# A change to a kernel

A Trainium2 kernel in raw Bass. Each change is traced through the code before it is run; then its result is given, and at the end why.

## The inputs

From the reference program:

~~~python
kernel_name = 'mk_decoder_postln_d1_seqx_r4_041e54'
~~~

The reference program's inputs, by name, type and shape:

~~~text
x: float32 [64, 128, 256]
ctx_1024: float32 [64, 128, 256]
L0_attn_w_in: float32 [768, 256]
L0_attn_w_out: float32 [256, 256]
L0_xattn_Wq: float32 [256, 256]
L0_xattn_bq: float32 [256]
L0_xattn_Wk: float32 [256, 256]
L0_xattn_bk: float32 [256]
L0_xattn_Wv: float32 [256, 256]
L0_xattn_bv: float32 [256]
L0_xattn_Wo: float32 [256, 256]
L0_xattn_bo: float32 [256]
L0_ffn_Wr: float32 [256, 8]
L0_ffn_br: float32 [8]
L0_ffn_W1: float32 [8, 256, 1024]
L0_ffn_b1: float32 [8, 1024]
L0_ffn_W2: float32 [8, 1024, 256]
L0_ffn_b2: float32 [8, 256]
~~~

## The kernel

This version passes the check below. Parts that the changes do not touch are left out, as marked.

~~~python
import concourse.bass as bass
from concourse import mybir
from contextlib import ExitStack
FP32 = mybir.dt.float32
BF16 = mybir.dt.bfloat16
FP32R = mybir.dt.float32r
FP16 = mybir.dt.float16
ALU = mybir.AluOpType
ACT = mybir.ActivationFunctionType
AX = mybir.AxisListType.X
P = 128
D = 256
# ... lines 13 to 15 left out
G = NB * P
# ... lines 17 to 27 left out
def attention_layers(nc, layer_groups, x_in, x_turned, ctx_turned, x1, x2_outs, w_self, w_cross, consts, logits_inputs):
# ... lines 29 to 33 left out
    with ExitStack() as c:
        def sb(name, shape, dt=FP32):
            return c.enter_context(nc.sbuf_tensor(tag + name, shape, dt))
# ... lines 37 to 64 left out
        mv = sb("mv", [P, 2, 2, 2])
        rstd = sb("rstd", [P, 2, 2])
# ... lines 67 to 115 left out
        def _(sp):
            def load_turned(g):
# ... lines 118 to 120 left out
                first = g % layer_groups * G
                src = (ctx_turned if cross(g) else x_turned)[:, first:first + G]
                sp.dma_start(turned[:, g % 2], src.rearrange("(t p) n -> p t n", p=P)).then_inc(t_loaded[g % 2], 16)
            def load_x(g):
# ... lines 125 to 129 left out
                first = g % layer_groups * G
                sp.dma_start(x[:, g % XB], (x1 if cross(g) else x_in)[first:first + G, :].rearrange("(b p) n -> p b n", p=P)).then_inc(x_loaded[g % XB], 16)
            def store(u):
                sp.wait_ge(y_ready, u + 1)
                first = u % (2 * layer_groups) * 2 * P
                for x_out in (x2_outs if cross(u // 2) else [x1]):
                    sp.dma_start(x_out[first:first + 2 * P, :].rearrange("(b p) n -> p b n", p=P),
# ... lines 137 to 142 left out
            sp.dma_start(q_scale[0][:], consts["q_scale_self"]).then_inc(small_in, 16)
            sp.dma_start(ident[:], consts["ident"]).then_inc(ident_in, 16)
            sp.dma_start(stage[:, 0:896], consts["past_tabs"]).then_inc(table_in, 16)
            sp.dma_start(stage[:, 2560:2688], consts["rows32_causal"]).then_inc(table_in, 16)
            load_weight(2, "wv", vo_in)
            sp.dma_start(stage[:, 2048:2560], consts["sel32_causal"]).then_inc(sel_in, 16)
            load_turned(1)
            load_weight(3, "wo", vo_in)
            sp.dma_start(stage[:, 2688:3200], consts["sel32"]).then_inc(sel_in, 16)
# ... lines 152 to 156 left out
            sp.dma_start(q_scale[1][:], consts["q_scale_cross"]).then_inc(bias_in, 16)
# ... lines 158 to 161 left out
            def load_for_logits():
                sp.dma_start(logits_inputs["ident"][:], consts["ident"]).then_inc(logits_inputs["const_in"], 16)
                sp.dma_start(logits_inputs["wr"][:], consts["wr"].rearrange("(t p) n -> p t n", p=P)).then_inc(logits_inputs["const_in"], 16)
                sp.dma_start(logits_inputs["br"][:], consts["br_padded"].rearrange("(p a) -> p a", a=1)).then_inc(logits_inputs["const_in"], 16)
# ... lines 166 to 427 left out
        def _(act):
# ... lines 429 to 482 left out
            def normalise(u):
                act.wait_ge(shift_done, u + 1)
                for n in range(2):
                    ins = nc.scalar.activation(y[:, u % 4, n, :], y[:, u % 4, n, :], ACT.Identity,
                                               bias=shift[:, u % 2, n:n + 1], scale=rstd[:, u % 2, n:n + 1])
# ... lines 488 to 541 left out
        def _(dve):
# ... lines 543 to 606 left out
            def deviation(u):
# ... lines 608 to 616 left out
                for n in range(2):
                    ins = nc.vector.bn_aggr(mv[:, u % 2, n, :], stats[:, u % 2, n, :])
                ins.then_inc(stats_done, 1)
            def split_weights(first, last, signal, done):
                dve.wait_ge(signal, 32)
                for i in range(first, last):
# ... lines 623 to 625 left out
                for i in range(first, last):
# ... lines 627 to 681 left out
        def _(pool):
# ... lines 683 to 694 left out
            def inverse_deviation(u):
# ... lines 696 to 698 left out
                nc.gpsimd.tensor_scalar(shift[:, u % 2, :], mv[:, u % 2, :, 0], -1.0, None, ALU.mult)
                nc.gpsimd.tensor_scalar(rstd[:, u % 2, :], mv[:, u % 2, :, 1], EPS, None, ALU.add).then_inc(eps_done, 1)
                pool.wait_ge(eps_done, u + 2)
                nc.gpsimd.tensor_tensor(rstd[:, u % 2, :], rstd[:, u % 2, :], minus_half[:], ALU.pow).then_inc(rstd_done, 1)
                pool.wait_ge(rstd_done, u + 1)
                nc.gpsimd.tensor_tensor(shift[:, u % 2, :], shift[:, u % 2, :], rstd[:, u % 2, :], ALU.mult).then_inc(shift_done, 1)
# ... lines 705 to 735 left out
I16 = mybir.dt.int16
U16 = mybir.dt.uint16
I32 = mybir.dt.int32
E = 8
HID = 1024
HT = HID // P
HIGH_BITS = 14
LOW_BITS = 16
HIGH_STEPS = HIGH_BITS // 2
STEPS = (HIGH_BITS + LOW_BITS) // 2
def step_of(i):
    if i < HIGH_STEPS:
        return float(1 << (HIGH_BITS - 2 - 2 * i))
    return float(1 << (LOW_BITS - 2 - 2 * (i - HIGH_STEPS))) / (1 << LOW_BITS)
def half_unit(i):
    return 0.5 if i < HIGH_STEPS else 0.5 / (1 << LOW_BITS)
LOGIT_LOADS = 4
def inputs_of_logits(nc, c):
    inputs = {"ident": c.enter_context(nc.sbuf_tensor("lg_ident", [P, P], FP32)),
              "wr": c.enter_context(nc.sbuf_tensor("lg_wr", [P, HALVES, E], FP32)),
              "br": c.enter_context(nc.sbuf_tensor("lg_br", [2 * E, 1], FP32)),
              "x2": c.enter_context(nc.sbuf_tensor("lg_x2", [P, LOGIT_LOADS, NB, D], FP32)),
              "const_in": c.enter_context(nc.semaphore("lg_const_in")),
              "x_loaded": [c.enter_context(nc.semaphore(f"lg_x_loaded{i}")) for i in range(LOGIT_LOADS)]}
    return inputs
def logits_block(nc, tiles, rows_dram, sum_dram, inputs, picks, consts):
    groups = tiles // NB
    LOADS = LOGIT_LOADS
    QUARTER = tiles // (groups // NB)
# ... lines 765 to 771 stand in the diff
        cand = c.enter_context(nc.sbuf_tensor("lg_cand", [P, tiles, E], FP32))
        gm = c.enter_context(nc.sbuf_tensor("lg_gm", [P, tiles, E], FP32))
        runs = c.enter_context(nc.sbuf_tensor("lg_runs", [P, TJ, E, CH], FP32))
        col = c.enter_context(nc.sbuf_tensor("lg_col", [P, tiles], FP32))
        col2 = c.enter_context(nc.sbuf_tensor("lg_col2", [P, tiles], FP32))
# ... lines 777 to 782 stand in the diff
        lT = c.enter_context(nc.sbuf_tensor("lg_lT", [2 * E, 2, G], FP32))
        tb = [c.enter_context(nc.psum_tensor(f"lg_T{i}", [P, G], FP32)) for i in range(4)]
        lb = [c.enter_context(nc.psum_tensor(f"lg_L{i}", [2 * E, G], FP32)) for i in range(2)]
        bb = [c.enter_context(nc.psum_tensor(f"lg_B{i}", [P, NB, 2, E], FP32)) for i in range(2)]
        ident, wr, br, x2, const_in, x_loaded = (inputs[name] for name in ("ident", "wr", "br", "x2", "const_in", "x_loaded"))
        wr_ready = c.enter_context(nc.semaphore("lg_wr_ready"))
        zeroed = c.enter_context(nc.semaphore("lg_zeroed"))
        t_full = c.enter_context(nc.semaphore("lg_t_full"))
        a_copied = c.enter_context(nc.semaphore("lg_a_copied"))
        d_copied = c.enter_context(nc.semaphore("lg_d_copied"))
        l_full = c.enter_context(nc.semaphore("lg_l_full"))
        l_done = c.enter_context(nc.semaphore("lg_l_done"))
        b_full = c.enter_context(nc.semaphore("lg_b_full"))
        b_done = c.enter_context(nc.semaphore("lg_b_done"))
        differences = c.enter_context(nc.semaphore("lg_differences"))
        exps = c.enter_context(nc.semaphore("lg_exps"))
        dve_done = c.enter_context(nc.semaphore("lg_dve_done"))
        gates_made = c.enter_context(nc.semaphore("lg_gates_made"))
        runs_made = c.enter_context(nc.semaphore("lg_runs_made"))
# ... lines 802 to 808 stand in the diff
            for g in range(LOADS, groups):
# ... lines 810 to 816 stand in the diff
                             logits[:, k * QUARTER:(k + 1) * QUARTER, :]).then_inc(gates_stored, 16)
        @block.tensor
        def _(pe):
            pe.wait_ge(const_in, 48)
            pe.wait_ge(wr_ready, 1)
            def logits_of(g):
                pe.wait_ge(a_copied, 2 * g + 2)
                pe.wait_ge(d_copied, 2 * g + 2)
                if g >= 2:
                    pe.wait_ge(l_done, g - 1)
                for part in range(2):
                    for t in range(HALVES):
                        last = nc.tensor.matmul(lb[g % 2][:, :], wr_s[:, t, :, :].rearrange("p a e -> p (a e)"),
                                                xT[:, g % 2, part, t, :],
                                                start=(part == 0 and t == 0), stop=(part == 1 and t == HALVES - 1))
                last.then_inc(l_full, 1)
            def back(g):
                pe.wait_ge(l_done, g + 1)
                if g >= 2:
                    pe.wait_ge(b_done, g - 1)
# ... lines 837 to 858 left out
            pe.wait_ge(runs_made, tiles // QUARTER)
# ... lines 860 to 864 left out
        def _(act):
# ... lines 866 to 874 left out
            act.wait_ge(const_in, 48)
# ... lines 876 to 887 left out
            exponential(tiles // QUARTER - 1)
        @block.vector
        def _(dve):
            def take(g):
                dve.wait_ge(b_full, g + 1)
                nc.vector.tensor_reduce(logits[:, g * NB:(g + 1) * NB, :], bb[g % 2][:, :, :, :].rearrange("p n a e -> p n e a"),
                                        AX, ALU.add).then_inc(b_done, 1)
            n = [0]
            def link(ins):
                n[0] += 1
                ins.then_inc(dve_done, 1)
                dve.wait_ge(dve_done, n[0])
# ... lines 900 to 902 left out
            lower = iota8[:].unsqueeze(1).to_broadcast([P, QUARTER, E])
            def subtract_largest(k):
                ts = slice(k * QUARTER, (k + 1) * QUARTER)
                dve.wait_ge(b_done, (k + 1) * NB)
                link(v.tensor_reduce(col[:, ts], logits[:, ts], AX, ALU.max))
                v.tensor_tensor(pr[:, ts], logits[:, ts], wide(col[:, ts]), ALU.subtract).then_inc(differences, 1)
# ... lines 909 to 915 left out
            def choose(k, kth):
                ts = slice(k * QUARTER, (k + 1) * QUARTER)
                src, chosen = ((pr, first), (gm, second))[kth]
# ... lines 919 to 925 left out
            def keep_gates(k):
                ts = slice(k * QUARTER, (k + 1) * QUARTER)
                link(v.tensor_tensor(eq[:, ts], first[:, ts], second[:, ts], ALU.add))
                v.tensor_tensor(logits[:, ts], pr[:, ts], eq[:, ts], ALU.mult).then_inc(gates_made, 1)
                dve.wait_ge(gates_made, k + 1)
                for j in range(TJ):
                    ins = v.scalar_tensor_tensor(runs[:, j, :, k * QUARTER // TJ:(k + 1) * QUARTER // TJ],
                                                 eq[:, ts].rearrange("p (c j) e -> p j e c", j=TJ)[:, j], -1.0,
                                                 logits[:, ts].rearrange("p (c j) e -> p j e c", j=TJ)[:, j], ALU.add, ALU.add)
                ins.then_inc(runs_made, 1)
            nc.vector.memset(zero[:], 0.0)
            dve.wait_ge(const_in, 48)
            link(nc.vector.tensor_copy(wr_s[:, :, 0, :], wr[:]))
            nc.vector.tensor_tensor(wr_s[:, :, 1, :], wr[:], wr_s[:, :, 0, :].bitcast(FP32), ALU.subtract).then_inc(wr_ready, 1)
            for g in range(groups):
                for half in range(HALVES):
                    dve.wait_ge(a_copied, 2 * g + half + 1)
                    nc.vector.tensor_tensor(xT[:, g % 2, 1, half, :], tb[2 * (g % 2) + half][:, :],
                                            xT[:, g % 2, 0, half, :].bitcast(FP32), ALU.subtract).then_inc(d_copied, 1)
# ... lines 945 to 951 stand in the diff
                if k >= 1 and step == 1:
                    divide(k - 1)
                    choose(k - 1, 0)
                if k >= 1 and step == 2:
                    choose(k - 1, 1)
                    keep_gates(k - 1)
            take(groups - 2)
            take(groups - 1)
            k = tiles // QUARTER - 1
            subtract_largest(k)
            divide(k)
            choose(k, 0)
            choose(k, 1)
            keep_gates(k)
            dve.wait_ge(b_full, groups + 1)
            v.tensor_copy(gt[:], tb[0][:])
def route_block(nc, tiles, cap, picks, rows_dram, ids, sh, consts):
    LT = -(-cap // P)
    ROWS = E * LT
    dump = ROWS * P
    BATCH = 16
    PARTS = tiles // BATCH
# ... lines 974 to 984 stand in the diff
        def sem(name):
            return c.enter_context(nc.semaphore("rt_" + name))
        cand = sb("cand", [P, tiles, E])
        st = sb("slot_t", [P, tiles, E])
        col = sb("col", [P, tiles])
        same = sb("same", [P, P])
        before = sb("before", [P, P])
        ebase = sb("ebase", [P, 1])
        above = sb("above", [P, F])
        equal = sb("equal", [P, F])
        ones = sb("ones", [P, F])
        sc_a = sb("sc_a", [P, F])
        sc_e = sb("sc_e", [P, F])
        junk = sb("junk", [P, F])
        base = sb("base", [P, 1])
        tries = sb("tries", [P, 3])
        ahead = sb("ahead", [P, 3])
        third = sb("third", [P, STEPS, 3])
        passed = sb("passed", [P, 3])
        kept = sb("kept", [P, 1])
        high = sb("high", [P, F])
# ... lines 1006 to 1014 stand in the diff
        tot = sb("tot", [P, 2])
        off = sb("off", [P, 2])
        need = sb("need", [P, 1])
        slots = sb("slots", [P, Q], I32)
        places = sb("places", [P, 2, Q], I32)
        lane_h = sb("lane_h", [P, Q], FP16)
        row_h = sb("row_h", [P, Q], FP16)
        iota_row = sb("iota_row", [P, P])
        iota_h = sb("iota_h", [P, P], FP16)
        tag = sb("tag", [P, tiles])
        part_base = sb("part_base", [P, PARTS])
        dummy = sb("dummy", [P, 1])
        hit_lane = sb("hit_lane", [P, RING, BATCH, P], FP16)
        hit_row = sb("hit_row", [P, RING, BATCH, ROWS], FP16)
        tagged = sb("tagged", [P, RING, BATCH, ROWS], FP16)
        id_parts = sb("id_parts", [P, PARTS, ROWS])
        found = sb("found", [P, PARTS, ROWS])
        shifts = sb("shifts", [P, PARTS, ROWS])
        id_sum = sb("id_sum", [P, ROWS])
        hits = sb("hits", [P, ROWS])
        empty = sb("empty", [P, ROWS])
        xg, x_loaded, xT, chosen, gate, ident, T = (sh[name] for name in ("xg", "x_loaded", "xT", "chosen", "gate", "ident", "T"))
        weights = ((sh["w1_in"], sh["w1"][0], "w1"), (sh["w2_in"], sh["w2"][0], "w2"))
        cleared = sem("cleared")
        bi = c.enter_context(nc.psum_tensor("rt_I", [P, PARTS, ROWS], FP32))
        bt = c.enter_context(nc.psum_tensor("rt_T", [P, G], FP32))
        bc = c.enter_context(nc.psum_tensor("rt_C", [P, G], FP32))
        bn = [c.enter_context(nc.psum_tensor(f"rt_N{i}", [P, G], FP32)) for i in range(2)]
        const_in, dve_done, pe_done, total, tried, low_made = (
            sem(n) for n in ("const_in", "dve_done", "pe_done", "total", "tried", "low_made"))
        counted_dve, counted_act = (sem(n) for n in ("counted_dve", "counted_act"))
        ids_made = sem("ids_made")
        lanes_hit = sem("lanes_hit")
        rows_hit = sem("rows_hit")
        tags_made = sem("tags_made")
        dve_tags = sem("dve_tags")
        batch_done = sem("batch_done")
        routed = sem("routed")
        block = c.enter_context(nc.Block())
# ... lines 1054 to 1060 stand in the diff
            sp.dma_start(sh["b1"][:, 0], consts["b1"][0:1].rearrange("a (t p) -> p (a t)", p=P),
                         allow_slow_non_contiguous=True).then_inc(sh["small_in"], 16)
            sp.dma_start(sh["b2"][:, 0], consts["b2"][0:1].to_broadcast([P, D])).then_inc(sh["small_in"], 16)
            sp.dma_start(sh["mask"][:, 0], consts["expert_mask"][0:1].to_broadcast([P, E])).then_inc(sh["small_in"], 16)
            sp.wait_ge(gates_stored, 64)
            sp.wait_ge(ids_made, 2)
        @block.scalar
        def _(act):
# ... lines 1069 to 1074 stand in the diff
                    nc.scalar.activation(marks[:, 2, :], (high if i < HIGH_STEPS else key)[:], ACT.Sign, bias=tries[:, 2:3], scale=-1.0,
                                         accum_out=cnt[:, i % 2, 2:3]).then_inc(counted_act, 1)
            act.wait_ge(sh["w_in"], 32)
            for src, dst, _ in weights:
                nc.scalar.copy(dst[:, 0], src[:]).then_inc(sh["w_hi"], 1)
            for b in range(Q // BATCH):
                part, kth = divmod(b, 2)
                if b % DVE_TAGS == DVE_TAGS - 1:
                    continue
                act.wait_ge(rows_hit, b + 1)
                for k in range(BATCH):
                    t = part * BATCH + k
                    ins = nc.scalar.activation(tagged[:, b % RING, k, :], hit_row[:, b % RING, k, :], ACT.Copy, scale=tag[:, t:t + 1])
                ins.then_inc(tags_made, 1)
            for half in range(HALVES):
                act.wait_ge(sh["t_full"], half + 1)
# ... lines 1091 to 1104 stand in the diff
            pe.wait_ge(routed, 2)
            for j in range(TJ):
                last = nc.tensor.matmul(bt[:, j * P:(j + 1) * P], gt[:, j * P:(j + 1) * P], ident[:],
                                        start=True, stop=True, is_transpose=True)
            last.then_inc(pe_done, 1)
            for b in range(Q // BATCH):
                part, kth = divmod(b, 2)
                pe.wait_ge(lanes_hit, b + 1)
                pe.wait_ge(tags_made, b + 1 - (b + 1) // DVE_TAGS)
                if b % DVE_TAGS == DVE_TAGS - 1:
                    pe.wait_ge(dve_tags, (b + 1) // DVE_TAGS)
                for k in range(BATCH):
                    last = nc.tensor.matmul(bi[:, part, :], hit_lane[:, b % RING, k, :], tagged[:, b % RING, k, :],
                                            start=(b % 2 == 0 and k == 0), stop=(b % 2 == 1 and k == BATCH - 1))
                last.then_inc(batch_done, 1)
            pe.wait_ge(x_loaded[0], 16 * parts[0])
            for half in range(HALVES):
                for k, (off, n) in enumerate(tiles_of[0]):
                    last = nc.tensor.matmul(T[half][:, off:off + n], xg[0:n, 0, k, half * P:(half + 1) * P], ident[0:n, 0:n],
                                            start=True, stop=True, is_transpose=True)
                last.then_inc(sh["t_full"], 1)
        @block.vector
        def _(dve):
            n = [0]
            def link(ins):
                n[0] += 1
                ins.then_inc(dve_done, 1)
                dve.wait_ge(dve_done, n[0])
# ... lines 1133 to 1145 stand in the diff
                src = high if i < HIGH_STEPS else key
                for j in range(2):
                    with nc.allow_low_precision(reason="whole numbers up to 512"):
# ... lines 1149 to 1154 stand in the diff
                else:
                    link(v.scalar_tensor_tensor(base[:], kept[:], step_of(i - 1), base[:], ALU.mult, ALU.add))
                    if not final:
                        link(v.tensor_scalar(ahead[:], third[:, i + 1, :], base[:, 0:1], None, ALU.add))
                dve.wait_ge(total, i + 1)
                link(v.tensor_scalar(passed[:], bn[i % 2][:, 0:3], 0.0, 0.0, ALU.is_le, ALU.add, accum_out=kept[:]))
                if final:
                    link(v.scalar_tensor_tensor(base[:], kept[:], step_of(i), base[:], ALU.mult, ALU.add))
                else:
                    v.scalar_tensor_tensor(tries[:], kept[:].to_broadcast([P, 3]), step_of(i), ahead[:], ALU.mult, ALU.add).then_inc(tried, 1)
                    dve.wait_ge(tried, i + 2)
            for i in range(HIGH_STEPS):
                try_bits(i)
            v.tensor_copy(tries[:], third[:, HIGH_STEPS, :])
            dve.wait_ge(low_made, 1)
            v.scalar_tensor_tensor(key[:], high[:], base[:, 0:1], low[:], ALU.subtract, ALU.add).then_inc(tried, 1)
            dve.wait_ge(tried, HIGH_STEPS + 1)
# ... lines 1172 to 1177 stand in the diff
            link(v.tensor_tensor_scan(sc_e[:], ones[:], equal[:], 0.0, ALU.mult, ALU.add))
            v.tensor_copy(tot[:, 0:1], sc_a[:, F - 1:F])
            link(v.tensor_copy(tot[:, 1:2], sc_e[:, F - 1:F]))
            v.memset(junk[:, 0:1], 0.0).then_inc(routed, 1)
            dve.wait_ge(pe_done, 1)
            link(v.tensor_copy(off[:], bc[:, 4:6]))
            link(v.tensor_scalar(need[:], bc[:, 6:7], -1.0, float(cap), ALU.mult, ALU.add))
            link(v.scalar_tensor_tensor(sc_e[:], sc_e[:], off[:, 1:2], equal[:], ALU.add, ALU.subtract))
            link(v.scalar_tensor_tensor(sc_a[:], sc_a[:], off[:, 0:1], above[:], ALU.add, ALU.subtract))
            link(v.scalar_tensor_tensor(equal[:], sc_e[:], need[:, 0:1], equal[:], ALU.is_lt, ALU.mult))
            link(v.scalar_tensor_tensor(sc_a[:], sc_e[:], need[:, 0:1], sc_a[:], ALU.min, ALU.add))
            link(v.tensor_tensor(equal[:], equal[:], above[:], ALU.add))
            v.scalar_tensor_tensor(gt[:], sc_a[:], ebase[:, 0:1], equal[:], ALU.add, ALU.mult).then_inc(routed, 1)
            dve.wait_ge(pe_done, 2)
            for j in range(TJ):
                ins = v.tensor_copy(st[:].rearrange(by_run, j=TJ)[:, j], bt[:].rearrange("p (j e c) -> p j e c", j=TJ, e=E)[:, j])
            link(ins)
            for kth, picked in enumerate((first, second)):
                link(v.tensor_tensor(cand[:], picked[:], st[:], ALU.mult))
                link(v.tensor_reduce(col[:], cand[:], AX, ALU.add))
                link(v.tensor_scalar(slots[:, kth * tiles:(kth + 1) * tiles], col[:], float(dump), None, ALU.add))
            v.tensor_scalar(places[:, 0, :], slots[:], P - 1, None, ALU.bitwise_and)
            v.tensor_copy(iota_h[:], iota_row[:])
# ... lines 1201 to 1203 left out
            for b in range(Q // BATCH):
                part, kth = divmod(b, 2)
                qs = slice(kth * tiles + part * BATCH, kth * tiles + (part + 1) * BATCH)
# ... lines 1207 to 1219 left out
            for first_row, end_row in ((0, LT), (LT, ROWS)):
# ... lines 1221 to 1224 left out
                link(v.tensor_tensor(shifts[:, :, rs], found[:, :, rs],
                                     part_base[:].unsqueeze(2).to_broadcast([P, PARTS, end_row - first_row]), ALU.mult))
                v.tensor_scalar(empty[:, rs], hits[:, rs], 0.0, dummy[:, 0:1], ALU.is_equal, ALU.mult)
                link(v.tensor_tensor(id_parts[:, :, rs], id_parts[:, :, rs], shifts[:, :, rs], ALU.add))
                link(v.tensor_reduce(id_sum[:, rs], id_parts[:, :, rs].rearrange("p a r -> p r a"), AX, ALU.add))
                v.tensor_tensor(ids[:].rearrange("p e b -> p (e b)")[:, rs], id_sum[:, rs], empty[:, rs], ALU.add).then_inc(ids_made, 1)
            for k, (src, dst, _) in enumerate(weights):
                dve.wait_ge(sh["w_hi"], k + 1)
                v.tensor_tensor(dst[:, 1], src[:], dst[:, 0].bitcast(FP32), ALU.subtract).then_inc(sh["w_lo"], 1)
            dve.wait_ge(sh["small_in"], 48)
            dve.wait_ge(x_loaded[0], 16 * parts[0])
            v.tensor_tensor(chosen[:, 0:parts[0], :], xg[:, 0, 0:parts[0], D:D + E],
                            sh["mask"][:, 0, :].unsqueeze(1).to_broadcast([P, parts[0], E]), ALU.mult).then_inc(sh["chosen_ready"], 1)
            dve.wait_ge(sh["chosen_ready"], 1)
            v.tensor_reduce(gate[:, 0, 0:parts[0]], chosen[:, 0:parts[0], :], AX, ALU.add).then_inc(sh["gate_ready"], 1)
            for half in range(HALVES):
                dve.wait_ge(sh["x_hi"], half + 1)
                v.tensor_tensor(xT[:, 0, 1, half, :widths[0]], T[half][:, 0:widths[0]],
                                xT[:, 0, 0, half, :widths[0]].bitcast(FP32), ALU.subtract).then_inc(sh["x_lo"], 1)
# ... lines 1244 to 1257 stand in the diff
                for b, (_, n) in enumerate(tiles_of[s]):
                    at = starts[s] + b
                    nc.gpsimd.indirect_dma_start(xg[0:n, s, b, :], None, rows_dram,
                                                 bass.IndirectOffsetOnAxis(ap=ids[0:n, 0, at:at + 1], axis=0),
                                                 bounds_check=rows_dram.shape[0] - 1).then_inc(x_loaded[s], 16)
XG = 4
NC_CHUNKS = 3
AHEAD = XG - 1
ROUTED = 2
ACT_EARLY = (0, 1)
POOL_GROUPS = (2, 3)
DVE_GROUPS = (14, 15)
OWN_AFTER = (6, 9)
SPARE = 2
def chunks_of(cap):
    LT = -(-cap // P)
    NC = NC_CHUNKS
    used = cap + cap % 2
    parts = [LT // NC] * (NC - 1) + [LT - (NC - 1) * (LT // NC)]
# ... lines 1277 to 1280 left out
def shared_by_route_and_experts(nc, c, cap):
    _, _, _, widths, _ = chunks_of(cap)
    W = max(widths)
    def sb(name, shape, dt=FP32):
        return c.enter_context(nc.sbuf_tensor("ex_" + name, shape, dt))
# ... lines 1286 to 1304 left out
def experts_block(nc, tiles, cap, rows_dram, ids, sh, sum_dram, out_dram, w, consts):
    LT = -(-cap // P)
    NC, parts, starts, widths, tiles_of = chunks_of(cap)
    W = max(widths)
    UP = 4
    HR = 4
    assert LT % 2 == 0 and W <= G
    with ExitStack() as c:
        def sb(name, shape, dt=FP32):
            return c.enter_context(nc.sbuf_tensor("ex_" + name, shape, dt))
        def sem(name):
            return c.enter_context(nc.semaphore("ex_" + name))
        w1_in, w2_in, w_in = sh["w1_in"], sh["w2_in"], sh["w_in"]
        w1 = [sh["w1"][0], sb("w1_odd", [P, 2, HALVES, HID], FP32R)]
        w2 = [sh["w2"][0], sb("w2_odd", [P, 2, HT, D], FP32R)]
        b1, b2, mask, xg, x_loaded, xT, chosen, gate, ident, T = (
            sh[name] for name in ("b1", "b2", "mask", "xg", "x_loaded", "xT", "chosen", "gate", "ident", "T"))
        small_in, t_full, x_hi, x_lo, gate_ready, chosen_ready, w_hi, w_lo = (
            sh[name] for name in ("small_in", "t_full", "x_hi", "x_lo", "gate_ready", "chosen_ready", "w_hi", "w_lo"))
        h = sb("h", [P, HR, W])
        hT = sb("hT", [P, 2, 2, HT, W], FP32R)
        raw = sb("raw", [P, NB, D])
        o = sb("o", [P, 2, NB, D])
# ... lines 1328 to 1334 stand in the diff
        spaces = [flat[:, k * NB * D:(k + 1) * NB * D].rearrange("p (b n) -> p b n", b=NB)
                  for flat in (w1_in[:].rearrange("p t n -> p (t n)"), w2_in[:].rearrange("p t n -> p (t n)")) for k in range(2)]
        spaces += [o[:, k] for k in range(2)] + [spare[:, k] for k in range(SPARE)]
        U = [c.enter_context(nc.psum_tensor(f"ex_U{i}", [P, G], FP32)) for i in range(UP)]
        Dn = [c.enter_context(nc.psum_tensor(f"ex_D{i}", [P, D], FP32)) for i in range(2)]
        u_full = sem("u_full")
        u_done = sem("u_done")
        h_lo = sem("h_lo")
        d_full = sem("d_full")
        d_done = sem("d_done")
        o_ready = sem("o_ready")
        added = [sem(f"added{i}") for i in range(2)]
        bulk_in = [sem(f"bulk_in{i}") for i in range(len(spaces))]
        again = groups - len(spaces)
        early_stored = [sem(f"early_stored{g}") for g in range(again)]
        late_stored = sem("late_stored")
        own_in = [sem(f"own_in{ch}") for ch in range(NC)]
        bulk_stats, bulk_rates, bulk_made_act, bulk_made_pool, bulk_made_dve = (
            sem(n) for n in ("bulk_stats", "bulk_rates", "bulk_made_act", "bulk_made_pool", "bulk_made_dve"))
        act_groups = [g for g in range(groups) if g not in POOL_GROUPS and g not in DVE_GROUPS]
# ... lines 1355 to 1373 left out
        def tiles_before(e, ch):
            return e * LT + starts[ch]
# ... lines 1376 to 1381 left out
        def own_at(ch):
            return tiles + starts[ch]
# ... lines 1384 to 1390 left out
        def _(sp):
# ... lines 1392 to 1395 left out
            def load_small(e, j):
# ... lines 1397 to 1400 left out
                sp.dma_start(mask[:, j], consts["expert_mask"][ix].to_broadcast([P, E])).then_inc(small_in, 16)
            def body(e, j, ch):
# ... lines 1403 to 1410 left out
                if ch == 1:
                    if isinstance(e, int) and e == 0:
                        sp.wait_ge(small_in, 48)
                    else:
                        sp.wait_ge(o_ready, LT * e)
# ... lines 1416 to 1434 left out
        def _(pe):
# ... lines 1436 to 1444 left out
            def up(e, j, ch, first=0, last_m=HT):
# ... lines 1446 to 1450 left out
                for m in range(first, last_m):
# ... lines 1452 to 1486 left out
        def _(act):
# ... lines 1488 to 1494 left out
            def round_w(e, j, which):
                if which == 0:
                    act.wait_ge(w_in, 32 * (e + 1))
                    if not (isinstance(e, int) and e < 2):
                        act.wait_ge(d_full, LT * (e - 1))
                src, dst = ((w1_in, w1), (w2_in, w2))[which]
                nc.scalar.copy(dst[j][:, 0], src[:]).then_inc(w_hi, 1)
# ... lines 1502 to 1524 left out
            def normalise_bulk(g):
                act.wait_ge(bulk_rates, g + 1)
                for b in range(NB):
                    t = g * NB + b
                    ins = nc.scalar.activation(space(g)[:, b, :], space(g)[:, b, :], ACT.Identity,
                                               bias=shift[:, t:t + 1], scale=rstd[:, t:t + 1])
                ins.then_inc(bulk_made_act, 1)
            pairwise(act, body)
            def normalise_own(ch):
                act.wait_ge(own_rates, ch + 1)
                for b, (_, n) in enumerate(tiles_of[ch]):
                    at = own_at(ch) + b
                    ins = nc.scalar.activation(total_rows(ch, b, n), total_rows(ch, b, n), ACT.Identity,
                                               bias=shift[0:n, at:at + 1], scale=rstd[0:n, at:at + 1])
# ... lines 1539 to 1547 left out
        def _(dve):
# ... lines 1549 to 1568 left out
            def rest_w(e, j, which):
                dve.wait_ge(w_hi, 2 * e + which + 1)
                src, dst = ((w1_in, w1), (w2_in, w2))[which]
                nc.vector.tensor_tensor(dst[j][:, 1], src[:], dst[j][:, 0].bitcast(FP32), ALU.subtract).then_inc(w_lo, 1)
            def rest_h(e, j, ch, first=0, last=HT):
                s = e * NC + ch
                n = widths[ch]
                for m in range(first, last):
# ... lines 1577 to 1579 left out
            def bulk_statistics(first, last):
                for t in range(first, last):
# ... lines 1582 to 1585 left out
                    if b == NB - 1:
                        ins.then_inc(tile_stats, 1)
                        dve.wait_ge(tile_stats, g + 1)
                        for u in range(g * NB, t + 1):
                            ins = nc.vector.bn_aggr(mv[:, u, :], stats[:, u, :])
                        ins.then_inc(bulk_stats, 1)
            def own_statistics(ch):
# ... lines 1593 to 1595 left out
                for b, (_, n) in enumerate(tiles_of[ch]):
                    dve.wait_ge(own_stats, starts[ch] + b + 1 + ch)
                    ins = nc.vector.bn_aggr(mv[0:n, own_at(ch) + b, :], stats[0:n, own_at(ch) + b, :])
# ... lines 1599 to 1613 left out
            def normalise_bulk(g):
                dve.wait_ge(bulk_rates, g + 1)
                for b in range(NB):
                    t = g * NB + b
                    ins = nc.vector.tensor_scalar(space(g)[:, b, :], space(g)[:, b, :], rstd[:, t:t + 1], shift[:, t:t + 1], ALU.mult, ALU.add)
# ... lines 1619 to 1633 left out
            def body(e, j, ch):
                nx = shifted(e, j, ch, 1)
                if e == E - 1:
# ... lines 1637 to 1649 left out
                    else:
# ... lines 1651 to 1655 left out
                        take_own(2, (38, 38), ((38, 42), (42, 46), (46, 50), (50, tiles)))
# ... lines 1657 to 1674 left out
            nc.vector.memset(mv[:, tiles + LT - 1, :], 0.0)
            pairwise(dve, body)
        @block.gpsimd
        def _(pool):
# ... lines 1679 to 1723 left out
            def rates(first, n, done):
                ts = slice(first, first + n)
                nc.gpsimd.tensor_scalar(shift[:, ts], mv[:, ts, 0], -1.0, None, ALU.mult)
                nc.gpsimd.tensor_scalar(rstd[:, ts], mv[:, ts, 1], EPS, None, ALU.add).then_inc(rate_chain, 1)
                pool.wait_ge(rate_chain, links[0] + 1)
                nc.gpsimd.tensor_tensor(rstd[:, ts], rstd[:, ts], minus_half[:, 0:n], ALU.pow).then_inc(rate_chain, 1)
                pool.wait_ge(rate_chain, links[0] + 2)
                links[0] += 2
                nc.gpsimd.tensor_tensor(shift[:, ts], shift[:, ts], rstd[:, ts], ALU.mult).then_inc(done, 1)
# ... lines 1733 to 1735 left out
            for g in range(groups):
                pool.wait_ge(bulk_stats, g + 1)
                rates(g * NB, NB, bulk_rates)
                if g in POOL_GROUPS:
                    pool.wait_ge(bulk_rates, g + 1)
                    for b in range(NB):
                        t = g * NB + b
                        ins = nc.gpsimd.tensor_scalar(space(g)[:, b, :], space(g)[:, b, :], rstd[:, t:t + 1], shift[:, t:t + 1],
# ... lines 1744 to 1753 left out
            for g in range(again):
                pool.wait_ge(early_stored[g], 16)
            pool.wait_ge(late_stored, 16 * (groups - again))
            for ch in range(NC):
                pool.wait_ge(own_made, ch + 1)
                for b, (_, n) in enumerate(tiles_of[ch]):
                    at = starts[ch] + b
                    nc.gpsimd.indirect_dma_start(out_dram, bass.IndirectOffsetOnAxis(ap=ids[0:n, E - 1, at:at + 1], axis=0),
                                                 total_rows(ch, b, n), None, bounds_check=out_dram.shape[0] - 1).then_inc(own_stored, 16)
            pool.wait_ge(own_stored, 16 * LT)
def decoder_layer(nc, ins, out):
    tokens = ins["x"].shape[0]
    cap = -(-tokens * 12 // (10 * E))
    groups = tokens // G
    x1 = nc.dram_tensor("x1", [tokens, D], FP32, kind="Internal").ap()
    rows = nc.dram_tensor("rows", [tokens + P, D + E], FP32, kind="Internal").ap()
    total = nc.dram_tensor("total", [tokens + P, D], FP32, kind="Internal").ap()
    with ExitStack() as c:
        picks = {"logits": c.enter_context(nc.sbuf_tensor("logits", [P, tokens // P, E], FP32)),
# ... lines 1773 to 1778 stand in the diff
            attention_layers(nc, groups, ins["x"], ins["x_turned"], ins["ctx_turned"], x1, [rows[:, 0:D], total],
                             {k: ins["attn_" + k] for k in ("wq", "wk", "wv", "wo")},
                             {k: ins["xattn_" + k] for k in ("wq", "wk", "wv", "wo", "bq", "bk", "bv", "bo")}, ins, inputs)
            logits_block(nc, tokens // P, rows, total, inputs, picks, ins)
        moe(nc, tokens, cap, ins, rows, total, out, picks)
def moe(nc, tokens, cap, ins, rows, total, out, picks):
    tiles = tokens // P
    with ExitStack() as c:
        ids = c.enter_context(nc.sbuf_tensor("ids", [P, E, -(-cap // P)], I32))
        sh = shared_by_route_and_experts(nc, c, cap)
        route_block(nc, tiles, cap, picks, rows, ids, sh, ins)
        experts_block(nc, tiles, cap, rows, ids, sh, total, out, {k: ins[k] for k in ("w1", "w2", "b1", "b2")}, ins)
def tables(tokens):
    import numpy as np
    cap = -(-tokens * 12 // (10 * E))
    pos = np.arange(P)
    slopes = (2.0 ** (-8.0 / H * (np.arange(H, dtype=np.float32) + 1.0))).astype(np.float32)
    lane = pos % 32
    span = 6
# ... lines 1798 to 1836 left out
    same = (pos[:, None] // ch == pos[None, :] // ch).astype(np.float32)
    before = same * (pos[:, None] < pos[None, :])
    slots = -(-cap // P) * P
    ebase = (pos // ch * slots - E * slots).astype(np.float32).reshape(P, 1)
    limits = np.zeros((P, 3), np.float32)
    for j, most in enumerate((tokens - cap, tokens - cap, tokens - 2 * cap)):
        limits[0, j] = np.float16(-most)
        limits[1, j] = -most - limits[0, j]
    iota8 = np.tile(np.arange(E, dtype=np.float32) - E, (P, 1))
    return {"ident": np.eye(P, dtype=np.float32), "sel32": sel.reshape(P, G),
            "sel32_causal": sel_causal.reshape(P, G), "rows32": np.zeros((P, P), np.float32), "rows32_causal": rows_causal,
            "q_scale_self": own * DK ** -0.5, "q_scale_cross": own,
            "past_tabs": past_tabs.astype(np.float32), "same_expert": same,
            "before": before.astype(np.float32), "ebase": ebase, "iota8": iota8.astype(np.float32),
            "iota_row": np.tile(np.arange(P, dtype=np.float32), (P, 1)), "tag": (np.arange(tokens // P)[None, :] % 16 * P + pos[:, None] + 1).astype(np.float32),
            "limits": limits, "part_base": np.tile(np.arange(tokens // P // 16, dtype=np.float32) * 16 * P - 1, (P, 1)),
            "dummy_row": (tokens + pos).astype(np.float32).reshape(P, 1), "expert_mask": np.eye(E, dtype=np.float32)}
# ... lines 1854 to 1871 left out
    ins, feed = {}, {}
# ... lines 1873 to 1875 left out
        ins[name] = nc.dram_tensor("in_" + name, v.shape, _mybir.dt.from_np(v.dtype), kind="ExternalInput").ap()
# ... lines 1877 to 1880 left out
~~~

## The check

Each version is built for the chip and then run in the instruction-level simulator with its race detector on. The run must end, and the outputs must be finite and agree with the reference within bounds. A version can fail by a data race, a semaphore race, a deadlock, NaN or inf, wrong values, a read of memory that it has not written, or a refusal by the build. The simulator fills memory that was never written with NaN and refuses most reads of bytes that still belong to an earlier tile. The race detector takes semaphore waits and drains, with what follows from them, as order. Queue order serves between TensorE's matmuls and transposes, except in the row-tile case below; on another engine it does not order a compute instruction's write after an earlier compute instruction's read, whatever the distance. It also counts as data races, when nothing orders them, two engines on one PSUM bank and 32-partition quadrant, reads included; two matmuls from different row tiles of one tiling mode into one bank and quadrant; and two Pool instructions in which different Q7 cores both read or both write the same 16 partitions, the cores being counted from each operand's start partition. A wait on an engine's compute instruction covers its earlier compute instructions. Most reads of SBUF or PSUM bytes last written under another tensor's name are refused, padding included.

## Change 1, to the kernel above

~~~diff
--- before.py
+++ after.py
@@ -765,7 +765,8 @@
     CH = P // E
     F = tiles * P // CH
     TJ = F // P
-    logits, first, second, gt, gates_stored = (picks[name] for name in ("logits", "first", "second", "gt", "gates_stored"))
+    logits, first, second, gt, same_h, limits_h, gates_stored = (
+        picks[name] for name in ("logits", "first", "second", "gt", "same_h", "limits_h", "gates_stored"))
     with ExitStack() as c:
         pr = c.enter_context(nc.sbuf_tensor("lg_probs", [P, tiles, E], FP32))
         eq = c.enter_context(nc.sbuf_tensor("lg_eq", [P, tiles, E], FP32))
@@ -777,6 +778,8 @@
         gates = c.enter_context(nc.sbuf_tensor("lg_gates", [P, 2, tiles], FP32))
         iota8 = c.enter_context(nc.sbuf_tensor("lg_iota8", [P, E], FP32))
         warm = c.enter_context(nc.sbuf_tensor("lg_warm", [P, 1], FP32))
+        same = c.enter_context(nc.sbuf_tensor("lg_same", [P, P], FP32))
+        limits = c.enter_context(nc.sbuf_tensor("lg_limits", [P, 3], FP32))
         wr_s = c.enter_context(nc.sbuf_tensor("lg_wr_s", [P, HALVES, 2, E], FP32R))
         zero = c.enter_context(nc.sbuf_tensor("lg_zero", [P, D + E], FP32))
         xT = c.enter_context(nc.sbuf_tensor("lg_xT", [P, 2, 2, HALVES, G], FP32R))
@@ -802,7 +805,8 @@
         block = c.enter_context(nc.Block())
         @block.sync
         def _(sp):
-            sp.dma_start(iota8[:], consts["iota8"]).then_inc(zeroed, 16)
+            for dst, name in ((iota8, "iota8"), (same, "same_expert"), (limits, "limits")):
+                sp.dma_start(dst[:], consts[name]).then_inc(zeroed, 16)
             sp.wait_ge(wr_ready, 1)
             sp.dma_start(rows_dram[groups * G:groups * G + P, :], zero[:]).then_inc(zeroed, 16)
             sp.dma_start(sum_dram[groups * G:groups * G + P, :], zero[:, 0:D]).then_inc(zeroed, 16)
@@ -810,7 +814,7 @@
                 sp.wait_ge(t_full, g - LOADS + 1)
                 sp.dma_start(x2[:, g % LOADS], rows_dram[g * G:(g + 1) * G, 0:D]
                              .rearrange("(b p) n -> p b n", p=P)).then_inc(x_loaded[g % LOADS], 16)
-            sp.wait_ge(zeroed, 48)
+            sp.wait_ge(zeroed, 80)
             for k in range(tiles // QUARTER):
                 sp.wait_ge(gates_made, k + 1)
                 sp.dma_start(rows_dram[k * QUARTER * P:(k + 1) * QUARTER * P, D:D + E].rearrange("(t p) e -> p t e", p=P),
@@ -945,7 +949,9 @@
                 if g >= 2:
                     take(g - 2)
                 if g == NB:
-                    dve.wait_ge(zeroed, 48)
+                    dve.wait_ge(zeroed, 80)
+                    v.tensor_copy(limits_h[:], limits[:])
+                    v.tensor_copy(same_h[:], same[:])
                 k, step = divmod(g - 1, NB)
                 if k >= 1 and step == 0:
                     subtract_largest(k - 1)
@@ -974,11 +980,13 @@
     _, parts, starts, widths, tiles_of = chunks_of(cap)
     DVE_TAGS = 4
     RING = 4
+    EARLY = 4
     Q = 2 * tiles
     CH = P // E
     F = tiles * P // CH
     TJ = F // P
-    first, second, gt, gates_stored = (picks[name] for name in ("first", "second", "gt", "gates_stored"))
+    first, second, gt, same_h, limits_h, gates_stored = (
+        picks[name] for name in ("first", "second", "gt", "same_h", "limits_h", "gates_stored"))
     with ExitStack() as c:
         def sb(name, shape, dt=FP32):
             return c.enter_context(nc.sbuf_tensor("rt_" + name, shape, dt))
@@ -1006,9 +1014,6 @@
         low = sb("low", [P, F])
         key = sb("key", [P, F])
         warm = sb("warm", [P, 1])
-        limits = sb("limits", [P, 3])
-        limits_h = sb("limits_h", [P, 3], FP16)
-        same_h = sb("same_h", [P, P], FP16)
         ones_h = sb("ones_h", [P, P], FP16)
         marks = sb("marks", [P, 3, F])
         cnt = sb("cnt", [P, 2, 3], FP16)
@@ -1054,7 +1059,7 @@
         @block.sync
         def _(sp):
             for dst, name in ((ident, "ident"), (same, "same_expert"), (before, "before"), (ebase, "ebase"),
-                              (iota_row, "iota_row"), (tag, "tag"), (part_base, "part_base"), (dummy, "dummy_row"), (limits, "limits")):
+                              (iota_row, "iota_row"), (tag, "tag"), (part_base, "part_base"), (dummy, "dummy_row")):
                 sp.dma_start(dst[:], consts[name]).then_inc(const_in, 16)
             for src, _, name in weights:
                 sp.dma_start(src[:], consts[name][0:1].rearrange("a (t p) n -> p (a t) n", p=P)).then_inc(sh["w_in"], 16)
@@ -1069,6 +1074,7 @@
             nc.scalar.activation(warm[:, 0:1], gt[:, 0:1], ACT.Sign)
             nc.scalar.activation(low[:], gt[:].bitcast(U16).rearrange("p (f a) -> p f a", a=2)[:, :, 0], ACT.Copy,
                                  scale=1.0 / (1 << LOW_BITS)).then_inc(low_made, 1)
+            act.wait_ge(cleared, 1)
             for i in range(STEPS):
                 act.wait_ge(tried, i + 1)
                 with nc.allow_low_precision(reason="whole numbers up to 512"):
@@ -1091,14 +1097,13 @@
                 nc.scalar.copy(xT[:, 0, 0, half, :widths[0]], T[half][:, 0:widths[0]]).then_inc(sh["x_hi"], 1)
         @block.tensor
         def _(pe):
-            pe.wait_ge(const_in, 144)
             pe.wait_ge(cleared, 1)
-            pe.wait_ge(tried, 1)
             for i in range(STEPS):
                 nc.tensor.matmul(bn[i % 2][:, 0:3], ones_h[:], limits_h[:], start=True, stop=False)
                 pe.wait_ge(counted_act, i + 1)
                 pe.wait_ge(counted_dve, i + 1)
                 nc.tensor.matmul(bn[i % 2][:, 0:3], same_h[:], cnt[:, i % 2, :], start=False, stop=True).then_inc(total, 1)
+            pe.wait_ge(const_in, 128)
             pe.wait_ge(routed, 1)
             nc.tensor.matmul(bc[:, 4:6], before[:], tot[:], start=True, stop=True)
             nc.tensor.matmul(bc[:, 6:8], same[:], tot[:], start=True, stop=True).then_inc(pe_done, 1)
@@ -1133,13 +1138,9 @@
             def wide(a):
                 return a.unsqueeze(2).to_broadcast([P, tiles, E])
             v = nc.vector
-            v.tensor_copy(high[:], gt[:].bitcast(I16).rearrange("p (f a) -> p f a", a=2)[:, :, 1])
-            dve.wait_ge(const_in, 144)
-            v.tensor_copy(limits_h[:], limits[:])
+            v.tensor_copy(high[:], gt[:].bitcast(I16).rearrange("p (f a) -> p f a", a=2)[:, :, 1]).then_inc(tried, 1)
             by_run = "p (c j) e -> p j e c"
-            link(v.tensor_copy(same_h[:], same[:]))
             dve.wait_ge(cleared, 1)
-            v.memset(junk[:, 0:1], 0.0).then_inc(tried, 1)
             dve.wait_ge(tried, 1)
             def try_bits(i):
                 first, final = i in (0, HIGH_STEPS), i in (HIGH_STEPS - 1, STEPS - 1)
@@ -1149,6 +1150,8 @@
                         ins = v.tensor_scalar(marks[:, j, :], src[:], tries[:, j:j + 1], 0.0, ALU.is_lt, ALU.add,
                                               accum_out=cnt[:, i % 2, j:j + 1])
                 ins.then_inc(counted_dve, 1)
+                if i == EARLY - 2:
+                    dve.wait_ge(cleared, 2)
                 if first:
                     v.memset(base[:], 0.0)
                     link(v.tensor_copy(ahead[:], third[:, i + 1, :]))
@@ -1172,6 +1175,8 @@
             for i in range(HIGH_STEPS, STEPS):
                 try_bits(i)
             t = base[:, 0:1]
+            dve.wait_ge(cleared, 3)
+            dve.wait_ge(const_in, 128)
             link(v.tensor_scalar(above[:], key[:], t, None, ALU.is_gt))
             link(v.tensor_scalar(equal[:], key[:], t, None, ALU.is_equal))
             link(v.tensor_tensor_scan(sc_a[:], ones[:], above[:], 0.0, ALU.mult, ALU.add))
@@ -1244,14 +1249,16 @@
         @block.gpsimd
         def _(pool):
             nc.gpsimd.memset(ones_h[:], 1.0)
-            for i in range(STEPS):
-                for j in range(3):
-                    nc.gpsimd.memset(third[:, i, j:j + 1], (j + 1) * step_of(i) - half_unit(i))
             for j in range(3):
                 nc.gpsimd.memset(tries[:, j:j + 1], (j + 1) * step_of(0) - half_unit(0))
+            for steps in (range(1, EARLY), range(EARLY, STEPS)):
+                for i in steps:
+                    for j in range(3):
+                        ins = nc.gpsimd.memset(third[:, i, j:j + 1], (j + 1) * step_of(i) - half_unit(i))
+                ins.then_inc(cleared, 1)
             nc.gpsimd.memset(ones[:], 1.0)
             nc.gpsimd.memset(xg[:, :, parts[-1] - 1, :], 0.0).then_inc(cleared, 1)
-            pool.wait_ge(cleared, 1)
+            pool.wait_ge(cleared, 3)
             pool.wait_ge(gates_stored, 64)
             pool.wait_ge(ids_made, 1)
             for s in range(ROUTED):
@@ -1328,7 +1335,7 @@
         groups = tiles // NB
         stats = sb("stats", [P, tiles + LT, 6])
         mv = sb("mv", [P, tiles + LT, 2])
-        rstd = sb("rstd", [P, tiles + LT])
+        rstd = mv[:, :, 1]
         shift = mv[:, :, 0]
         minus_half = sb("minus_half", [P, NB])
         spare = sb("spare", [P, SPARE, NB, D])
@@ -1773,6 +1780,8 @@
                  "first": c.enter_context(nc.sbuf_tensor("first", [P, tokens // P, E], FP16)),
                  "second": c.enter_context(nc.sbuf_tensor("second", [P, tokens // P, E], FP16)),
                  "gt": c.enter_context(nc.sbuf_tensor("gates_turned", [P, tokens // P * E], FP32)),
+                 "same_h": c.enter_context(nc.sbuf_tensor("same_h", [P, P], FP16)),
+                 "limits_h": c.enter_context(nc.sbuf_tensor("limits_h", [P, 3], FP16)),
                  "gates_stored": c.enter_context(nc.semaphore("gates_stored"))}
         with ExitStack() as near:
             inputs = inputs_of_logits(nc, near)
~~~

### Trace

1. Hunks in order.
 - `logits_block` unpacks `same_h`, `limits_h` from `picks`.
 - It gains `lg_same` (512 B per partition) and `lg_limits` (12 B).
 - SP loads three constants on `zeroed`; SP's wait goes 48 to 80.
 - DVE's wait at `g == NB` goes 48 to 80, followed by two casts to FP16.
 - `route_block` gains `EARLY = 4`, unpacks the two tensors, and drops its own `limits`, `limits_h`, `same_h` and one `const_in` load.
 - ACT gains `wait_ge(cleared, 1)`.
 - PE loses the first `const_in` wait and the `tried` wait; `const_in` 128 moves after the step loop.
 - DVE: `tried` now comes from the `high` copy; new waits for `cleared` 2 and 3 and `const_in` 128.
 - Pool: `third` is written in two parts, from index 1; `cleared` reaches 3.
 - Experts: `rstd` becomes `mv[:, :, 1]`.
 - `picks` gains the two FP16 tensors.

2. `zeroed`. SP issues `iota8`, `same`, `limits` (48), then, after `wr_ready`, the two stores from `zero` (32). The total is 80, and both printed waits ask for exactly 80, so no partial sum of several DMAs can release one early. The five DMAs come before SP's `t_full` waits, and `wr_ready` comes from DVE's prologue, before its `g` loop. So DVE waiting at `g == 4` blocks nothing that SP needs first. With `DVE_GROUPS = (14, 15)` there are 16 groups and 64 tiles, so `g == 4` does occur and the casts run once. `choose` first runs for quarter 0 at `k >= 1`, later than that wait, so `iota8` is covered.

3. Casts. `v.tensor_copy(limits_h[:], limits[:])` and the one for `same_h` read SBUF FP32 that the DMAs have landed and write SBUF FP16 on DVE, which is legal. `limits` row 0 is already an FP16 value and row 1 is the remainder, the same values as were cast in route before.

4. Does PE in route read `same_h` and `limits_h` without a wait? `pe.wait_ge(tried, 1)` is gone and `cleared` says nothing of DVE's logits work. The writes are in the previous Block. The kept code shows what a Block end gives: the last DVE instruction there is `v.tensor_copy(gt[:], tb[0][:])` with no increment, and route's ACT opens with `activation(warm[:, 0:1], gt[:, 0:1], ACT.Sign)` with no wait. In the version that passes, that cross-engine read is ordered only by the block boundary. The casts are earlier on the same DVE queue, so the same boundary orders them.

5. `cleared` on Pool. The order is `ones_h`, `tries` (3 memsets), `third[1..3]` with +1, `third[4..14]` with +1, `ones`, then `xg` with +1. All increments come from one engine in order, and Pool waits for nothing before them. At 1: `ones_h`, `tries`, `third[1..3]`. At 2: all of `third`. At 3: `ones` and `xg`.

6. Is `third[:, 0, :]` still read? With `STEPS = 15`, `HIGH_STEPS = 7`: `i = 0` copies `third[1]`; `i = 1` uses `third[2]`; `i = 2` uses `third[3]`, with `dve.wait_ge(cleared, 2)` just before; `i = 3..5` use `third[4..6]`; `i = 6` is final and uses none. The boundary copy takes `third[7]`, `i = 7` copies `third[8]`, `i = 13` uses `third[14]`, and `i = 14` is final. Index 0 is never read in the printed lines, and every other index has its wait.

7. `tried`. The `high` copy gives 1. Trips 0 to 5 give 2 to 7; the `key` instruction gives 8, matching `wait_ge(tried, HIGH_STEPS + 1)`; trip 7 gives 9 = `i + 2`. ACT's trip `i` waits `i + 1`: trip 0 needs `high` (tried 1) and `tries` (Pool). Removing DVE's `cleared` wait from in front of the increment would leave ACT's read of `tries[:, 2:3]` unordered; the new `act.wait_ge(cleared, 1)` supplies that order. DVE itself waits both before `try_bits(0)`.

8. PE trip 0 reads `ones_h` (cleared 1) and `limits_h` (step 4), then `cnt` after both counted semaphores. Reuse of `bn[0]` at trip 2: PE has passed `counted_dve >= 2` in trip 1, which DVE raised after its linked read of `bn[0]` in trip 0. That order does not depend on the removed waits.

9. `const_in`. Eight loads remain, 128 in all. PE takes the wait before `before`, `same` and `ident`. In DVE's printed code before its wait, `try_bits` and `key` use `tries`, `high`, `low`, `third`, `base`, `ahead`, `kept`, `bn`, none of them DMA-loaded. `ones` is first read in the scans, after `cleared` 3; `ebase`, `iota_row`, `dummy` come later still. ACT reads `tag` only after `rows_hit`, which DVE raises past the wait. The removed `junk` memset fed no printed reader, and `junk` is rewritten at `routed`.

10. `xg`. Pool now waits `cleared` 3 before the gathers, so they follow the zeroing. PE and DVE readers wait for `x_loaded`, which follows the gathers.

11. `rstd = mv[:, :, 1]` is a view like `shift = mv[:, :, 0]`, which is already sliced as `[:, t:t + 1]` and `[0:n, at:at + 1]`. In `rates`, instruction 1 touches column 0 only; instruction 2 reads and writes column 1 element by element in place. The columns interleave at 8-byte steps but share no byte. `pow` waits `links + 1`, and the final product waits `links + 2`, so both chained reads of column 1 are ordered.

12. Does anyone still want the variance after it is overwritten? The printed readers of `mv[:, ts, 1]` are only `rates`, once per tile range. Does a writer come back? `bn_aggr` writes each bulk tile once and each own tile at `own_at(ch) + b`, before the `rates` that waits for it. The memset of `mv[:, tiles + LT - 1, :]` runs before `pairwise`, so the 50 unused partitions of the last own tile (1230 rows in 10 tiles leaves 78) hold 0 and give EPS to the power of -1/2, finite. Other groups' `bn_aggr` meanwhile write other tiles' bytes. ACT, DVE and Pool normalisers wait `bulk_rates` or `own_rates`, raised by the last product. Rate lines 1733 to 1735 and 1744 to 1753 are left out.

13. Space. In the experts phase `picks` adds 256 B and 6 B, rounded to at most 64 B, and `rstd` frees 74 × 4 = 296 B, so growth is at most 24 B and is negative with padding to 32 B. Route loses its `limits`. Logits gains about 0.8 KiB on buffers of moderate size. Attention gains under 0.4 KiB and its total cannot be formed. Names `same_h`, `limits_h`, `lg_same`, `lg_limits` clash with no printed tensor, and each is written under that name before it is read.

14. Weighing. No fault was found. The riskiest new access is PE's read of `limits_h` with no semaphore; the unguarded `gt` read of step 4 shows the block boundary orders it. Next is the `rstd` alias, closed by the two `rate_chain` waits. What remains is the unseen lines and the attention phase's space. The forecast is a pass.

Verdict before the run: it passes the check (chance of passing: 90 in 100).

### Result

The version passed the check. It also gave the right result on a Trainium2 chip.

## Why change 1 passed

A near version failed with a data race:

~~~text
RaceCondition: Single-core race (core 0)
READ(rt_tries) without proper synchronization with prior op WRITE(rt_tries) which is Pool instruction #387, but this READ is only synchronized with Pool instructions through #383.
Prior Instruction I-22135 :  PL Memset out=[dt.float32@rt_tries_set+2:[[3, 128], [1, 1]]] mode=Const constant=1178598912 
Current Instruction I-21479 : ACT Activation wait:S[rt_tried]>=1 out=[dt.float32@rt_marks_set+1024:[[1536, 128], [1, 512]], dt.float16@rt_cnt_set+2:[[6, 128], [1, 1]]] in=[dt.float32@rt_high_set:[[512, 128], [1, 512]], dt.float32@rt_tries_set+2:[[3, 128], [1, 1]], -1, 0] func=ActivationFunctionType.Sign  update:S[rt_counted_act]++1
~~~

From that version to this one:

~~~diff
--- before.py
+++ after.py
@@ -1075,4 +1075,5 @@
             nc.scalar.activation(low[:], gt[:].bitcast(U16).rearrange("p (f a) -> p f a", a=2)[:, :, 0], ACT.Copy,
                                  scale=1.0 / (1 << LOW_BITS)).then_inc(low_made, 1)
+            act.wait_ge(cleared, 1)
             for i in range(STEPS):
                 act.wait_ge(tried, i + 1)
~~~

The easiest place to break is ACT's first trip in `route_block`. It reads `tries` as `bias=tries[:, 2:3]`, and Pool writes `tries` with three memsets, one per column, the last of them writing those bytes.

The change moves `tried`'s first increment from the dropped `junk` memset, which stood after `dve.wait_ge(cleared, 1)`, to the copy into `high`, which stands before that wait. So `act.wait_ge(tried, i + 1)` at `i = 0` no longer implies that Pool has run.

The added `act.wait_ge(cleared, 1)` restores the order. Pool's first `cleared` increment is on the last memset of `third[1..3]`, after the `tries` memsets, and by the check a wait on an engine's compute instruction covers its earlier compute instructions.

The near version lacks only that line. Its message names the pair: Pool memset I-22135 writing `rt_tries` and ACT activation I-21479, waiting on `rt_tried` >= 1, reading it. ACT is synchronized with Pool only through #383, and the write is #387.

DVE keeps its own `cleared` wait before `try_bits(0)`, and PE keeps one before `ones_h`. The rule comes from the check and the message: a read needs order after the write, from a semaphore wait or a drain, with what follows from them.

The trace in hindsight. The forecast was right, and step 7 decided it: it names ACT's read of `tries[:, 2:3]` and the wait that orders it, exactly the near version's fault.

Step 5 is false in one phrase, "At 2: all of `third`": the loops start at 1, so only `third[1..14]` is written. Step 6 already shows that index 0 has no printed reader. The other counts hold: `zeroed` 80, `const_in` 128, `tried` 8 and 9.

Step 9's claim on `rows_hit`, step 12's rate calls and step 2's tile count lean on left-out lines. The pass settles, for the simulator, the unseen rate lines, the space, and the block boundary before PE's read of `limits_h`. The separate chip run gave the right result.

To carry over. When a semaphore's first increment moves ahead of a wait, list every engine that waits on that semaphore and check that each still has an order after the writes which the old position implied, here ACT's read of `tries`.
